# A change to a kernel

A Trainium2 kernel in raw Bass. Each change is traced through the code before it is run; then its result is given, and at the end why.

## The kernel

This version passes the check below. Parts that the changes do not touch are left out, as marked.

~~~python
from contextlib import ExitStack
import concourse.bass as bass
from concourse import mybir
F32 = mybir.dt.float32
F32R = mybir.dt.float32r
I32 = mybir.dt.int32
I16 = mybir.dt.int16
U16 = mybir.dt.uint16
U32 = mybir.dt.uint32
BF16 = mybir.dt.bfloat16
ALU = mybir.AluOpType
ACT = mybir.ActivationFunctionType
AX = mybir.AxisListType
ds = bass.ds
P = 128
NODES = 625
TILES = 5
FULL = TILES - 1
LAST = NODES - FULL * P
COLS = TILES * P
HALF = COLS // 2
EDGES = 10000
EDGE_ROWS = 125
EDGE_COLS = EDGES // EDGE_ROWS
RELS = 8
DIM = 768
KD = DIM // P
# ... lines 28 to 31 left out
GROUPS = RELS * TILES
# ... lines 33 to 39 left out
EXPERTS = 8
# ... lines 41 to 48 left out
SLOT_ROWS = 2 * P
CHOSEN = 2
MORE = NODES * CHOSEN // (SLOT_ROWS + 1)
XSLOTS = EXPERTS + MORE
CHOICES = TILES * CHOSEN
RING = 4
GHEADS, GCOL = 4, 256
# ... lines 56 to 61 left out
    def __init__(self, first, i=0, per=0):
# ... lines 63 to 68 left out
        self.eng, self.sem, self.before, self.n = eng, sem, 0, 0
    def step(self, ins):
        ins.then_inc(self.sem, 1)
        self.n += 1
# ... lines 73 to 75 left out
        self.start, self.per = self.before + self.n, per
        self.before, self.n = self.start + per * i, 0
    def leave(self, times):
        assert self.n == self.per, (self.n, self.per)
        self.before, self.n = self.start + self.per * times, 0
def build(nc, a, out):
    with ExitStack() as ctx:
        def dram(name, shape, dt):
            return nc.dram_tensor(name, shape, dt, kind="Internal").ap()
        def sem(name):
            return ctx.enter_context(nc.semaphore(name))
        def sems(name, n):
            return [sem(f"{name}{k}") for k in range(n)]
        def allocator(stack):
            def one(name, shape, dt):
                return stack.enter_context(nc.sbuf_tensor(name, shape, dt))
            def pair(name, shape):
                return one(name + "_hi", shape, F32R), one(name + "_lo", shape, F32R)
            return one, pair
# ... lines 95 to 100 left out
        XT = keep2("xt", [P, KD, COLS])
        raw = [keep(f"weight_raw{s}", [P, UNIT], F32) for s in range(2)]
        W = [keep2(f"weight{s}", [P, UNIT]) for s in range(2)]
        ident = keep("ident", [P, P], F32)
# ... lines 105 to 113 left out
        ps = ctx.enter_context(nc.psum_tensor("banks", [P, 8, BANK], F32))
# ... lines 115 to 129 left out
        with ExitStack() as here:
            srt, _ = allocator(here)
# ... lines 132 to 168 left out
        with ExitStack() as here:
            aj, _ = allocator(here)
# ... lines 171 to 187 left out
        with ExitStack() as here:
            ma, _ = allocator(here)
# ... lines 190 to 198 left out
        with ExitStack() as here:
            cs, _ = allocator(here)
# ... lines 201 to 212 left out
        with ExitStack() as here:
            g1, g12 = allocator(here)
# ... lines 215 to 218 left out
        with ExitStack() as here:
            g2, g22 = allocator(here)
            XT_more = g22("xt_more", [P, GAT1 // P - KD, COLS])
# ... lines 222 to 224 left out
            diag = [bias_row[0][:, 0:COLS], g2("diag", [P, COLS], F32)]
        late.close()
        with ExitStack() as here:
# ... lines 228 to 236 stand in the diff
            others = fe("others", [P, TILES, EXPERTS], F32)
            top = [fe(f"top{k}", [P, TILES, 8], F32) for k in range(CHOSEN)]
            top_at = [fe(f"top_at{k}", [P, TILES, 8], U32) for k in range(CHOSEN)]
            chosen = fe("chosen", [P, TILES, CHOSEN], F32)
            is_chosen = fe("is_chosen", [P, TILES, CHOSEN, EXPERTS], F32)
# ... lines 242 to 246 left out
            gate_of = fe("gate_of", [P, TILES, CHOSEN, EXPERTS], F32)
            gate = fe("gate", [P, TILES, CHOSEN], F32)
            before_e = fe("before_e", [P, P], F32)
            restart_e = fe("restart_e", [P, EXPERTS, CHOICES], F32)
            ones_e = fe("ones_e", [P, EXPERTS], F32)
            in_tile = fe("in_tile", [P, EXPERTS, CHOICES], F32)
            through = fe("through", [P, EXPERTS, CHOICES], F32)
            rank_of = fe("rank_of", [P, CHOICES, EXPERTS], F32)
            rank_e = fe("rank_e", [P, CHOICES], F32)
# ... lines 256 to 260 left out
            more_of = fe("more_of", [P, CHOICES, EXPERTS], F32)
            spill = fe("spill", [P, CHOICES], F32)
            is_more = fe("is_more", [P, CHOICES], F32)
            first_at = fe("first_at", [P, CHOICES], F32)
            place_f = fe("place_f", [P, CHOICES], F32)
            place = fe("place", [P, CHOICES], I32)
            past_e = fe("past_e", [1, MORE, EXPERTS], F32)
# ... lines 268 to 279 stand in the diff
                out_b = allocator(first)[0]("out_b", [EXPERTS, DIM], F32)
            hT = fe2("hT", [P, HC1, SLOT_ROWS])
        raw_ready = sems("raw_ready", 2)
# ... lines 283 to 288 left out
        vec_order = sem("vec_order")
        ln_var = sem("ln_var")
        ln_std = sem("ln_std")
        rows_ready = sem("rows_ready")
# ... lines 293 to 313 left out
        a_in = [sems(f"a_in{layer}_", 2) for layer in range(2)]
        a_ready = sems("a_ready", 2)
        cnt_full, cnt_used = sems("cnt_full", 2), sems("cnt_used", 2)
        agg_full, agg_val, agg_hi, agg_done = sems("agg_full", 2), sems("agg_val", 2), sems("agg_hi", 2), sems("agg_done", 2)
        tra_full, tra_used = sems("tra_full", 2), sems("tra_used", 2)
        ends = {e: sem(f"{e}_end") for e in ("pe", "act", "vec")}
# ... lines 320 to 325 stand in the diff
        comb_full = sem("comb_full")
        combT_ready = sem("combT_ready")
        in_b_full = sem("in_b_full")
# ... lines 329 to 334 left out
        slot_ready = [sems(f"slot_ready{n}_", 2) for n in range(2)]
        t_full = sems("t_full", 2)
        t_hi = sems("t_hi", 2)
        t_lo = sems("t_lo", 2)
        eraw_ready = [sems(f"eraw_ready{n}_", RING) for n in range(2)]
        e_hi = sems("e_hi", 2)
        e_lo = sems("e_lo", 2)
        e_used = sems("e_used", 2)
        h_full = sems("h_full", 2)
        h_act = sems("h_act", 2)
        h_lo = sems("h_lo", 2)
# ... lines 346 to 352 stand in the diff
        c_full, c_done = sem("c_full"), sem("c_done")
        gat_in = sems("gat_in", 2)
        late_in = sems("late_in", 2)
# ... lines 356 to 378 left out
        FFN_UNITS = [[(P, KD, HID0), (HP0, HC0, HID0B), (P, HB0, WCOL), (P, HB0, WCOL)],
                     [(P, KD, WCOL)] * 3 + [(P, HC1, YCOL1)] * 3]
        HIDDEN = [[(0, c * HP0, HP0, None, c, 0) for c in range(HC0)] + [(1, c * P, P, 0, HC0 + c, 1) for c in range(HB0)],
                  [(c // 3, c % 3 * P, P, None, c, 0) for c in range(HC1)]]
        OUTPUT = [(2, 2, WCOL, HB0, HC0), (3, 3, YCOL1, HC1, 0)]
        ROWS_AFTER = [0, 2]
# ... lines 385 to 391 stand in the diff
        out_rows = [x[:, :, :].rearrange("p k c -> p (k c)").bitcast(F32).rearrange("p (t d) -> p t d", t=TILES) for x in XT]
        LN_FFN, LN_IN1, LN_MIX_IN, LN_MIX_OUT, LN_GAT = [1, 7], 2, 3, 4, [5, 6]
        ROWS_0, ROWS_H, ROWS_FFN, ROWS_MIX_IN, ROWS_MIX_OUT, ROWS_H1 = 0, TILES, [2 * TILES, 6 * TILES], 3 * TILES, 4 * TILES, 5 * TILES
# ... lines 395 to 400 left out
        GAT = [(GHEADS, 1, KD), (1, DIM // GCOL, GAT1 // P)]
        FREE_A, FREE_B, FREE_C = 4, 2, 2
        FREE_AGG, FREE_TRA, FREE_CNT = 4, 2 * TILES, 2
        AGGS = 2 * KD
# ... lines 405 to 409 left out
        def mm3(pe, dst, s, m, start, stop, after=None):
            ins = pe.matmul(dst, s[0], m[0], start=start, stop=False)
            if after is not None:
                ins.then_inc(after, 1)
            pe.matmul(dst, s[0], m[1], start=False, stop=False)
            return pe.matmul(dst, s[1], m[0], start=False, stop=stop)
        def at(pair, *idx):
            return pair[0][idx], pair[1][idx]
        def unit_view(slot, k, n, rows=P):
# ... lines 419 to 421 left out
        def f32(ap):
            return ap.bitcast(F32)
# ... lines 424 to 429 left out
            for e in ends:
                eng.wait_ge(ends[e], n)
        def groups_of(kd):
# ... lines 433 to 438 stand in the diff
            with eng.Fori(0, XSLOTS // 2 - 1) as i:
                for b in range(2):
                    body(i, b, False)
            for b in range(2):
                body(XSLOTS // 2 - 1, b, b == 1)
        def cols_half(n):
            return slice((n % 2) * HALF, (n % 2 + 1) * HALF)
        def halves(ap):
            return ap.rearrange("p (h n) -> p h n", h=2)
        def wcols(c):
            return slice(c * WCOL, (c + 1) * WCOL)
        block = ctx.enter_context(nc.Block())
        @block.sync
        def _(sp):
# ... lines 453 to 461 left out
            def store():
                sp.dma_start(out[0:FULL * P, :].rearrange("(t p) d -> p t d", p=P), X[:, 0:FULL, :]).then_inc(stored, 16)
                sp.dma_start(out[FULL * P:NODES, :], X[0:LAST, FULL, :]).then_inc(stored, 16)
                sp.wait_ge(stored, 32)
            x = a["x"]
            sp.dma_start(X[:, 0:FULL, :], x[0:FULL * P, :].rearrange("(t p) d -> p t d", p=P)).then_inc(x_in, 16)
            sp.wait_ge(pad_zero, 1)
            sp.dma_start(X[0:LAST, FULL, :], x[FULL * P:NODES, :]).then_inc(x_in, 16)
# ... lines 470 to 544 left out
        def _(pool):
            def split(u, n, rows=P):
# ... lines 547 to 551 left out
                pool.tensor_tensor(hi, raw[s][0:rows, 0:n], zero_col[0:rows, :].broadcast_to([rows, n]), ALU.add).then_inc(hi_ready, 1)
# ... lines 553 to 558 left out
            pool.memset(X[:, FULL, :], 0.0).then_inc(pad_zero, 1)
            pool.memset(ident[:, :], 0.0).then_inc(consts, 1)
# ... lines 561 to 570 left out
            pool.iota(dst_iota[:, :], [[1, COLS]], base=0, channel_multiplier=0, allow_small_or_imprecise_dtypes=True).then_inc(consts, 1)
# ... lines 572 to 581 left out
            for j in range(PAIRS):
                for c in range(2):
                    split(Unit(U_MIX + 2 * j + c), KD * P * (2 - c))
                    while begun < min(EDGE_COLS, (2 * j + c + 1) * 8):
                        pool.indirect_dma_start(out=sorted_dram, out_offset=bass.IndirectOffsetOnAxis(ap=pos_i[:, begun:begun + 1], axis=0),
                                                in_=code_i[:, begun:begun + 1], in_offset=None).then_inc(scattered, 16)
# ... lines 588 to 593 left out
            def expert_splits(n):
# ... lines 595 to 597 left out
                pool.memset(restart_e[:, :, 1:CHOICES], 1.0).then_inc(consts, 1)
                pool.memset(restart_e[:, :, 0:1], 0.0).then_inc(consts, 1)
                pool.memset(before_e[:, :], 0.0).then_inc(consts, 1)
# ... lines 601 to 603 left out
                pool.sem_inc(e_lo[n], RING)
                units = FFN_UNITS[n]
                def low(i, b):
                    for c, (rows, k, cols) in enumerate(units):
                        s = (b * len(units) + c) % RING
                        hi, lo = at(W4[s], slice(0, rows), slice(0, k * cols))
# ... lines 610 to 613 left out
                for t in range(TILES):
                    rows = LAST if t == FULL else P
                    for k in range(CHOSEN):
                        j = t * CHOSEN + k
                        pool.indirect_dma_start(out=slot_rows_dram, out_offset=bass.IndirectOffsetOnAxis(ap=place[0:rows, j:j + 1], axis=0),
                                                in_=XE[0:rows, t, :], in_offset=None).then_inc(sent, 16)
                with pool.Fori(0, XSLOTS // 2) as i:
                    for b in range(2):
# ... lines 622 to 633 stand in the diff
            split_rest(U_MIX1, 4, 2, UNIT)
            split_rest(U_XL[0], GHEADS, 2, KD * GCOL)
            split_rest(U_XL[1], DIM // GCOL, 2, GAT1 // P * GCOL)
# ... lines 637 to 639 left out
        def _(act):
            def std_of(n):
                act.wait_ge(ln_var, TILES * (n + 1))
                act.activation(std[:, :], mv[:, :, 1], ACT.Sqrt, bias=eps_col[:, :]).then_inc(ln_std, 1)
            def transposes_hi(start, kd=KD):
                g = start
                for t in range(TILES):
                    for ks in groups_of(kd):
                        (into, k), n = chunk_of(ks[0]), len(ks)
# ... lines 649 to 658 left out
            act.dma_start(bias_row[0][:, :], a["L0_mix_b_qkv"][2 * DIM:3 * DIM].partition_broadcast(P)).then_inc(bias_in, 16)
            act.dma_start(bias_row[1][:, :], a["L0_mix_b_proj"].partition_broadcast(P)).then_inc(bias_in, 16)
# ... lines 661 to 664 left out
            act.dma_start(slot_rows_dram.rearrange("(s p) d -> p s d", p=P), zero_row[:, :].unsqueeze(1).broadcast_to([P, 2 * XSLOTS, DIM])).then_inc(cleared, 16)
# ... lines 666 to 670 left out
            with act.Fori(0, PAIRS) as j:
                for n in range(2):
                    act.wait_ge(A_full, 12 * j + 2 * n + 2)
                    act.activation(halves((qT, kT)[n][0][:, :]), ps[:, 2 * n:2 * n + 2, 0:HALF], ACT.Identity,
                                   bias=qk_bias[:, ds(n * KD + j, 1)]).then_inc(A_hi, 2)
# ... lines 676 to 679 left out
                for s in range(2):
# ... lines 681 to 686 left out
                    for n in range(2):
                        act.wait_ge(A_full, 12 * j + 4 * s + 2 * n + 6)
                        act.activation(halves(phi_qT[0][:, n, :]), ps[:, 2 * n:2 * n + 2, 0:HALF], ACT.Relu).then_inc(A_hi, 2)
# ... lines 690 to 696 left out
            act.dma_start(bias_row[0][:, :], a["L0_gnn_b1"].partition_broadcast(P)).then_inc(bias_in, 16)
            act.dma_start(bias_row[1][:, :], a["L0_gnn_b2"].partition_broadcast(P)).then_inc(bias_in, 16)
# ... lines 699 to 703 left out
            for layer in range(2):
# ... lines 705 to 708 left out
                act.sem_inc(a_ready[layer], FREE_BUF)
                with act.Fori(0, RELS // 2) as i:
                    for b in range(2):
# ... lines 712 to 714 left out
                        for n in range(AGGS):
                            act.wait_ge(agg_val[layer], FREE_AGG + AGGS * (2 * i + b) + n + 1)
                            act.activation(XT[0][:, n // 2, cols_half(n)], agg_f[n % 3][:, :], ACT.Copy).then_inc(agg_hi[layer], 1)
# ... lines 718 to 724 stand in the diff
                    act.dma_start(in_b_rows[m][0:EXPERTS * count, 0:width], src.rearrange("e (c p) -> (e c) p", p=width)).then_inc(gate_in, 16)
                std_of(LN_FFN[n])
                transposes_hi(TR_FFN[n])
                for m, (count, width) in enumerate(IN_B[n]):
                    act.wait_ge(in_b_full, 2 * n + m + 1)
                    act.activation(in_b[m][0:width, 0:EXPERTS * count], ps[0:width, 3 + m, 0:EXPERTS * count], ACT.Copy).then_inc(in_b_ready, 1)
# ... lines 731 to 737 stand in the diff
                def high(i, b, c):
                    u = (2 * i + b) * len(units) + c
                    s = (b * len(units) + c) % RING
# ... lines 741 to 747 left out
                def rows_hi(i, b):
                    for q in range(Q_T):
                        act.wait_ge(t_full[n], FREE_IN + 3 * (2 * i + b) + q + 1)
                        act.activation(XT[0][:, 2 * q:2 * q + 2, b * SLOT_ROWS:(b + 1) * SLOT_ROWS],
                                       ps[:, T_BANK + q, :].rearrange("p (k n) -> p k n", k=2), ACT.Copy).then_inc(t_hi[n], 1)
                def slot(i, b, last):
# ... lines 754 to 756 left out
                        rows_in(i + 1, b)
                    for v in range(len(units)):
                        for g, (unit, _, width, _, into, m) in enumerate(steps):
                            if unit != v:
                                continue
# ... lines 762 to 771 stand in the diff
                            high(i, b, v + AHEAD)
                    act.wait_ge(y_used[n], FREE_Y + 2 * OUTPUT[n][1] * (2 * i + b + 1))
                    act.dma_start(slot_at(slot_out_dram[n], i, b), y_rows[b][:, :, :]).then_inc(y_out[n][b], 16)
                for c in range(AHEAD):
                    high(0, 0, c)
                act.wait_ge(sent, 16 * CHOICES * (n + 1))
# ... lines 778 to 784 left out
            for t, name in ((in_gain, "ln_in_g"), (in_shift, "ln_in_b"), (out_gain, "ln_out_g"), (out_shift, "ln_out_b")):
                act.dma_start(t[:, :], a["L1_mix_" + name].partition_broadcast(P)).then_inc(mix_in, 16)
# ... lines 787 to 802 left out
            def gat(layer):
# ... lines 804 to 814 left out
                def weights_hi(g):
# ... lines 816 to 821 left out
                    act.activation(hi[:, FULL, :], ps[:, 5, 0:P], ACT.Copy).then_inc(pt_hi, 1)
                def exponentials(g):
                    act.wait_ge(e_ready, seen + g + 1)
                    act.activation(g_e[g % 2][:, :], g_e[g % 2][:, :], ACT.Exp, bias=g_neg[:, g % 2:g % 2 + 1]).then_inc(e_exp, 1)
# ... lines 826 to 837 left out
                for k, n in enumerate(("be", "br")):
                    act.dma_start(a_row[k][:, :], a[f"L1_gnn_{n}{layer + 1}"].partition_broadcast(P)).then_inc(late_in[layer], 16)
# ... lines 840 to 842 left out
            for k, n in enumerate(("L1_gnn_a_src1", "L1_gnn_a_dst1")):
                act.dma_start(a_row1[k][:, :], a[n].rearrange("h c -> (h c)").partition_broadcast(P)).then_inc(gat_in[0], 16)
            for n in row1:
                act.dma_start(row1[n][:, :], a[f"L1_gnn_{n}1"].partition_broadcast(P)).then_inc(gat_in[0], 16)
            gat(0)
            end_phase(act, "act", 11)
            for k, n in enumerate(("L1_gnn_a_src2", "L1_gnn_a_dst2")):
                act.dma_start(a_row2[k][:, :], a[n].rearrange("h c -> (h c)").partition_broadcast(P)).then_inc(gat_in[1], 16)
            act.dma_start(bias_row[0][:, :], a["L1_gnn_b2"].partition_broadcast(P)).then_inc(gat_in[1], 16)
            act.dma_start(bias_row[1][:, :], a["L1_gnn_g2"].partition_broadcast(P)).then_inc(gat_in[1], 16)
# ... lines 853 to 857 left out
        def _(vec):
# ... lines 859 to 888 left out
            def add_products(start, rows, bias=None, units=2, cols=WCOL):
                for j in range(units * TILES):
                    g = start + j
                    c, t = j // TILES, j % TILES
                    col = slice(c * cols, (c + 1) * cols)
                    vec.wait_ge(prod_full, g + 1)
                    vec.tensor_tensor(rows[:, t, col], ps[:, g % 8, 0:cols],
                                      rows[:, t, col] if bias is None else bias[:, col], ALU.add).then_inc(prod_used, 1)
# ... lines 897 to 929 left out
            every = [EDGE_ROWS, GROUPS, EDGE_COLS]
# ... lines 931 to 973 left out
            vec.sem_inc(A_done, FREE_A)
            vec.sem_inc(B_done, FREE_B)
            vec.sem_inc(C_done, FREE_C)
            with vec.Fori(0, PAIRS) as j:
# ... lines 978 to 982 left out
                for n in range(2):
# ... lines 984 to 986 left out
                    vec.tensor_tensor(v_f[:, t, :], ps[:, 4 + n, 0:w * P].rearrange("p (t d) -> p t d", t=w),
                                      bias_row[0][:, ds(j * P, P)].unsqueeze(1).broadcast_to([P, w, P]), ALU.add).then_inc(B_val, 1)
# ... lines 989 to 1009 left out
                vec.scalar_tensor_tensor(lo, ps[:, 6:8, 0:HALF], MIX0_SCALE, f32(hi), ALU.mult, ALU.subtract).then_inc(C_done, 2)
# ... lines 1011 to 1021 left out
            vec.sem_inc(slot_done, FREE_SUM)
            with vec.Fori(0, SLOTS // 2) as i:
# ... lines 1024 to 1030 left out
                for b in range(2):
# ... lines 1032 to 1035 left out
                    vec.tensor_tensor(block_of, block_of, ps[:, 2 * b:2 * b + 2, 0:HALF], ALU.add).then_inc(slot_done, 1)
# ... lines 1037 to 1043 left out
            for layer in range(2):
# ... lines 1045 to 1052 left out
                vec.sem_inc(cnt_used[layer], FREE_CNT)
                vec.sem_inc(agg_val[layer], FREE_AGG)
                vec.sem_inc(agg_done[layer], FREE_DONE)
                vec.sem_inc(tra_used[layer], FREE_TRA)
                with vec.Fori(0, RELS // 2) as i:
                    for b in range(2):
                        for n in range(2):
                            vec.wait_ge(cnt_full[layer], 4 * i + 2 * b + n + 1)
                            vec.tensor_scalar(cnt_m[:, n, :], ps[:, 6 + n, 0:HALF], 1.0, None, ALU.max).then_inc(cnt_used[layer], 1)
# ... lines 1062 to 1066 left out
                        for n in range(AGGS + 1):
                            if n < AGGS:
                                vec.wait_ge(agg_full[layer], FREE_BUF * AGGS + AGGS * (2 * i + b) + n + 1)
                                vec.wait_ge(agg_done[layer], AGGS * (2 * i + b) + n + 1)
                                vec.tensor_tensor(agg_f[n % 3][:, :], ps[:, n % 4, 0:HALF], inv[b][:, n % 2, :], ALU.mult).then_inc(agg_val[layer], 1)
                            if n > 0:
                                m = n - 1
                                vec.wait_ge(agg_hi[layer], AGGS * (2 * i + b) + m + 1)
                                vec.tensor_tensor(XT[1][:, m // 2, cols_half(m)], agg_f[m % 3][:, :], f32(XT[0][:, m // 2, cols_half(m)]),
# ... lines 1076 to 1083 left out
            def experts(n):
                normalise(LN_FFN[n], X, XE)
                transposes_lo(TR_FFN[n])
                vec.wait_ge(gate_in, 16 * (5 + 4 * n))
                order.step(vec.tensor_copy(gate_w[0][:, :, :], gate_raw[:, :, :]))
# ... lines 1089 to 1097 stand in the diff
                    order.wait()
                    vec.tensor_tensor(diff[:, :, :], scores[:, :, :], total[:, :].unsqueeze(2).broadcast_to(every), ALU.subtract).then_inc(gate_arg, 1)
                    vec.wait_ge(gate_exp, n + 1)
# ... lines 1101 to 1104 left out
                    order.step(vec.tensor_tensor(choice[:, :, :], expo[:, :, :], share[:, :].unsqueeze(2).broadcast_to(every), ALU.mult))
                    order.wait()
                values = (scores, choice)[n]
                vec.wait_ge(consts, 14 + 6 * (n + 1))
                for k in range(CHOSEN):
# ... lines 1110 to 1118 left out
                    ins = vec.tensor_tensor(is_chosen[:, :, k, :], chosen[:, :, k].unsqueeze(2).broadcast_to(every),
                                            iota_e[:, :].unsqueeze(1).broadcast_to(every), ALU.is_equal)
# ... lines 1121 to 1126 left out
                        ins.then_inc(chosen_ready, 1)
                if n == 0:
                    vec.tensor_tensor(diff[:, :, :], scores[:, :, :], top[0][:, :, 0].unsqueeze(2).broadcast_to(every), ALU.subtract).then_inc(gate_arg, 1)
# ... lines 1130 to 1136 stand in the diff
                order.wait()
                order.step(vec.tensor_scalar(need_e[:, :], through[:, :, CHOICES - 1], float(SLOT_ROWS - 1), None, ALU.add))
                order.step(vec.tensor_tensor(in_tile[:, :, :], through[:, :, :], in_tile[:, :, :], ALU.subtract))
                order.wait()
                order.step(vec.tensor_scalar(need_es[:, :], need_e[:, :], SLOT_ROWS.bit_length() - 1, None, ALU.arith_shift_right))
                order.step(vec.tensor_tensor(rank_of[:, :, :], ps[:, 1, 0:CHOICES * EXPERTS].rearrange("p (j e) -> p j e", e=EXPERTS),
                                             in_tile[:, :, :].rearrange("p e j -> p j e"), ALU.add))
# ... lines 1144 to 1167 left out
                vec.tensor_copy(place[:, :], place_f[:, :]).then_inc(placed, 1)
# ... lines 1169 to 1200 left out
                vec.tensor_copy(combT[:, 0:FULL * P], ps[0:EXPERTS, 5, 0:FULL * P]).then_inc(combT_ready, 1)
                vec.tensor_copy(combT[:, FULL * P:COLS], ps[0:EXPERTS, 6, 0:P]).then_inc(combT_ready, 1)
                add_products(PR_FFN[n], X)
                steps = HIDDEN[n]
                _, units, cols, _, _ = OUTPUT[n]
                def rows_lo(i, b):
                    for q in range(Q_T):
                        vec.wait_ge(t_hi[n], 3 * (2 * i + b) + q + 1)
                        hi, lo = at(XT, slice(None), slice(2 * q, 2 * q + 2), slice(b * SLOT_ROWS, (b + 1) * SLOT_ROWS))
# ... lines 1210 to 1217 stand in the diff
                    vec.wait_ge(y_out[n][b], 16 * i + 16)
                    for y in range(2 * units):
# ... lines 1220 to 1232 stand in the diff
                        order.step(vec.scalar_tensor_tensor(X[rows, t, :], out_rows[k][rows, t, :], gate[rows, t, k:k + 1], X[rows, t, :], ALU.mult, ALU.add))
                order.wait()
            experts(0)
# ... lines 1236 to 1265 left out
            vec.sem_inc(c_added, FREE_BUF)
# ... lines 1267 to 1272 left out
            for t in range(TILES):
                own = csum[:, t, t * P:(t + 1) * P]
                vec.tensor_tensor(own, own, ident[:, :], ALU.add).then_inc(c_added, 1)
# ... lines 1276 to 1282 left out
            def gat(layer):
# ... lines 1284 to 1288 left out
                width = units * GCOL
                def xl_chunk(h, u, t):
# ... lines 1291 to 1297 left out
                    for k in range(2):
                        sums = part_of[k][:, t, u:u + 1] if units > 1 else alpha[k][h % 2][:, t:t + 1]
                        col = slice((h * units + u) * GCOL, (h * units + u + 1) * GCOL)
# ... lines 1301 to 1305 left out
                def diagonal(h):
# ... lines 1307 to 1314 left out
                    for t in range(TILES):
                        vec.tensor_scalar(diag[layer][:, t * P:(t + 1) * P], ident[:, :], alpha[0][h % 2][:, t:t + 1], None, ALU.mult).then_inc(diag_ready, 1)
# ... lines 1317 to 1337 left out
                def weights_lo(g):
# ... lines 1339 to 1341 left out
                    vec.tensor_tensor(lo[:, FULL, :], ps[:, 5, 0:P], f32(hi[:, FULL, :]), ALU.subtract).then_inc(pt_done, 1)
# ... lines 1343 to 1374 left out
                bias, gain = (row1["b"], row1["g"]) if layer == 0 else bias_row
# ... lines 1376 to 1413 left out
        def _(pe):
# ... lines 1415 to 1427 left out
            def products(start, first, act_of, kd=KD, units=2, cols=WCOL):
                g = start
                for c in range(units):
                    pe.wait_ge(unit_ready, first + c + 1)
# ... lines 1432 to 1508 left out
            pe.sem_inc(slot_full, FREE_HOT)
# ... lines 1510 to 1519 left out
            for layer in range(2):
# ... lines 1521 to 1525 left out
                pe.sem_inc(agg_full[layer], FREE_BUF * AGGS)
                with pe.Fori(0, RELS // 2) as i:
                    for b in range(2):
# ... lines 1529 to 1543 left out
                        for c in range(2):
                            pe.wait_ge(unit_ready, U_REL[layer] + 4 * i + 2 * b + c + 1)
                            w = unit_view(c, KD, WCOL)
                            for t in range(TILES):
                                n = c * TILES + t
                                pe.wait_ge(tra_used[layer], FREE_TRA - 2 + 2 * TILES * (2 * i + b) + n + 1)
                                for k in range(KD):
                                    ins = mm3(pe, ps[:, 4 + n % 2, 0:WCOL], at(XT, slice(None), k, slice(t * P, (t + 1) * P)), at(w, slice(None), k),
                                              k == 0, k == KD - 1)
# ... lines 1553 to 1555 left out
            def experts(n):
                transposes(TR_FFN[n], XE, ROWS_FFN[n])
                pe.wait_ge(tr_done, TR_FFN[n] + SET)
                pe.wait_ge(gate_in, 16 * (5 + 4 * n))
                for m, (count, width) in enumerate(IN_B[n]):
# ... lines 1561 to 1576 stand in the diff
                    ins.then_inc(rank_full, 1)
                pe.wait_ge(comb_ready, n + 1)
                for t in range(TILES):
                    ins = pe.transpose(ps[0:EXPERTS, 5 + t // 4, (t % 4) * P:(t % 4 + 1) * P], comb[:, t, :], ident[:, :])
# ... lines 1581 to 1583 left out
                for j in range(2 * TILES):
                    pe.wait_ge(prod_used, PR_FFN[n] + j - 7)
                    c, t = j // TILES, j % TILES
                    pe.matmul(ps[:, (PR_FFN[n] + j) % 8, 0:WCOL], combT[:, t * P:(t + 1) * P], out_b[:, wcols(c)], start=True, stop=True).then_inc(prod_full, 1)
                pe.wait_ge(prod_used, PR_FFN[n] + SET)
                steps, sizes = HIDDEN[n], FFN_UNITS[n]
                first_y, units, cols, ks, first_h = OUTPUT[n]
                def rows_t(i, b):
                    pe.wait_ge(slot_ready[n][b], 16 * i + 16)
                    for q in range(Q_T):
                        pe.wait_ge(t_lo[n], 3 * (2 * i + b) + q + 1)
                        for k in range(2):
                            for half in range(2):
                                ins = pe.transpose(ps[:, T_BANK + q, (2 * k + half) * P:(2 * k + half + 1) * P],
                                                   slot_in[b][:, half, (2 * q + k) * P:(2 * q + k + 1) * P], ident[:, :])
                        ins.then_inc(t_full[n], 1)
                def slot(i, b, last):
                    def weights(u):
                        pe.wait_ge(e_lo[n], RING + (2 * i + b) * len(sizes) + u + 1)
                        rows, k, width = sizes[u]
                        return unit_view((b * len(sizes) + u) % RING, k, width, rows)
                    pe.wait_ge(t_lo[n], FREE_T + 3 * (2 * i + b + 1))
                    before_u = -1
                    for g, (u, col, width, src, _, _) in enumerate(steps):
                        done = 2 * len(steps) * i + b * len(steps)
                        after = None
                        if u != before_u:
                            after = e_used[n] if u > 0 else None
# ... lines 1612 to 1628 stand in the diff
                            w = weights(first_y + c)
                        pe.wait_ge(y_used[n], 2 * units * (2 * i + b) + y + 1)
                        for k in range(ks):
                            ins = mm3(pe, ps[:, 2 + half, 0:cols], at(hT, slice(None), first_h + k, slice(half * P, (half + 1) * P)),
                                      at(w, slice(None), k), k == 0, k == ks - 1, e_used[n] if k == 0 and half == 0 else None)
                        ins.then_inc(y_full[n], 1)
                    pe.drain().then_inc(e_used[n], 1)
                pe.sem_inc(e_used[n], RING)
                pe.sem_inc(t_full[n], FREE_IN)
# ... lines 1638 to 1758 left out
~~~

## The check

Each version is built for the chip and then run in the instruction-level simulator with its race detector on. The run must end, and the outputs must be finite and agree with the reference within bounds. A version can fail by a data race, a semaphore race, a deadlock, NaN or inf, wrong values, a read of memory that it has not written, or a refusal by the build. The simulator fills memory that was never written with NaN and refuses most reads of bytes that still belong to an earlier tile.

## Change 1, to the kernel above

~~~diff
--- before.py
+++ after.py
@@ -228,9 +228,8 @@
             fe, fe2 = allocator(here)
             raw_more = [fe(f"weight_raw{s}", [P, UNIT], F32) for s in range(2, RING)]
             W_more = [fe2(f"weight{s}", [P, UNIT]) for s in range(2, RING)]
-            gate_raw = fe("gate_raw", [P, KD, EXPERTS], F32)
             gate_w = fe2("gate_w", [P, KD, EXPERTS])
-            gate_b = fe("gate_b", [P, EXPERTS], F32)
+            gate_b = fe("gate_b", [EXPERTS, 1], F32)
             iota_e = fe("iota_e", [P, EXPERTS], F32)
             scores = fe("scores", [P, TILES, EXPERTS], F32)
             choice = fe("choice", [P, TILES, EXPERTS], F32)
@@ -268,12 +267,15 @@
             slot_expert_f = fe("slot_expert_f", [1, XSLOTS], F32)
             slot_expert = fe("slot_expert", [1, XSLOTS], I32)
             iota_m = fe("iota_m", [1, MORE], F32)
-            in_b_rows = [fe(f"in_b_rows{m}", [P, P], F32) for m in range(2)]
             in_b = [fe(f"in_b{m}", [P, EXPERTS * HC1], F32) for m in range(2)]
             slot_in = [fe(f"slot_in{s}", [P, 2, DIM], F32) for s in range(2)]
-            h_f = [fe(f"h_f{s}", [P, SLOT_ROWS], F32) for s in range(2)]
+            h_f = [fe(f"h_f{s}", [P, SLOT_ROWS], F32) for s in range(5)]
             with ExitStack() as first:
-                combT = allocator(first)[0]("combT", [EXPERTS, COLS], F32)
+                start = allocator(first)[0]
+                scoresT = start("scoresT", [EXPERTS, COLS], F32)
+                combT = start("combT", [EXPERTS, COLS], F32)
+                gate_raw = start("gate_raw", [P, KD, EXPERTS], F32)
+                in_b_rows = [start(f"in_b_rows{m}", [P, P], F32) for m in range(2)]
             y_rows = [bias_rows, fe("y_rows", [P, 2, DIM], F32)]
             with ExitStack() as first:
                 XE = allocator(first)[0]("xe_rows", [P, TILES, DIM], F32)
@@ -320,6 +322,7 @@
         gate_in = sem("gate_in")
         gate_split = sem("gate_split")
         gate_full = sem("gate_full")
+        scoresT_ready = sem("scoresT_ready")
         gate_arg = sem("gate_arg")
         gate_exp = sem("gate_exp")
         comb_ready = sem("comb_ready")
@@ -346,7 +349,7 @@
         y_full = sems("y_full", 2)
         y_used = sems("y_used", 2)
         y_out = [sems(f"y_out{n}_", 2) for n in range(2)]
-        back = sem("back")
+        back = sems("back", 2)
         mix_in, kv_rows, kv_full, norm_done = sem("mix_in"), sem("kv_rows"), sem("kv_full"), sem("norm_done")
         c_in = sems("c_in", 2)
         c_added = sem("c_added")
@@ -385,7 +388,9 @@
         IN_B = [[(HC0, HP0), (HB0, P)], [(HC1, P)]]
         Q_T = KD // 2
         T_BANK = 5
-        FREE_H, FREE_LO, FREE_Y, FREE_T, FREE_IN = 2, 2, 2, Q_T, 2 * Q_T
+        H_BANKS = (0, 1, 4)
+        FREE_H = FREE_LO = [5, 3]
+        FREE_Y, FREE_T, FREE_IN = 2, Q_T, 2 * Q_T
         AHEAD = RING - 1
         SPLITS = [XSLOTS * len(u) for u in FFN_UNITS]
         RAW4, W4 = raw + raw_more, W + W_more
@@ -433,6 +438,11 @@
             return [range(c, min(c + 3, kd)) for c in range(0, kd, 3)]
         def chunk_of(g):
             return (XT, g) if g < KD else (XT_more, g - KD)
+        def hidden_at(n, b, g, width):
+            s = (b * len(HIDDEN[n]) + g) % FREE_H[n]
+            per = 2 if n == 0 else 1
+            at_col = s % per * SLOT_ROWS
+            return ps[0:width, H_BANKS[s // per], at_col:at_col + SLOT_ROWS], h_f[s][0:width, :]
         def slot_at(base, i, b):
             return base[ds((2 * i + b) * SLOT_ROWS, SLOT_ROWS), :].rearrange("(h p) d -> p h d", p=P)
         def slot_pairs(eng, body):
@@ -622,12 +632,12 @@
                         low(i, b)
                 for b in range(2):
                     pool.wait_ge(y_out[n][b], 16 + 16 * (XSLOTS // 2))
-                for t in range(TILES):
-                    rows = LAST if t == FULL else P
-                    for k in range(CHOSEN):
+                for k in range(CHOSEN):
+                    for t in range(TILES):
+                        rows = LAST if t == FULL else P
                         j = t * CHOSEN + k
                         pool.indirect_dma_start(out=out_rows[k][0:rows, t, :], out_offset=None, in_=slot_out_dram[n],
-                                                in_offset=bass.IndirectOffsetOnAxis(ap=place[0:rows, j:j + 1], axis=0)).then_inc(back, 16)
+                                                in_offset=bass.IndirectOffsetOnAxis(ap=place[0:rows, j:j + 1], axis=0)).then_inc(back[k], 16)
             after_phase(pool, 7)
             expert_splits(0)
             pool.wait_ge(e_used[0], RING + SPLITS[0])
@@ -718,7 +728,7 @@
                 end_phase(act, "act", (5, 7)[layer])
             def experts(n, router_w, router_b, out_bias, in_biases):
                 act.dma_start(gate_raw[:, :, :], chunks(router_w)).then_inc(gate_in, 16)
-                act.dma_start(gate_b[:, :], router_b.partition_broadcast(P)).then_inc(gate_in, 16)
+                act.dma_start(gate_b[:, :], router_b.rearrange("(e o) -> e o", o=1)).then_inc(gate_in, 16)
                 act.dma_start(out_b[:, :], out_bias).then_inc(gate_in, 16)
                 for m, src in enumerate(in_biases):
                     count, width = IN_B[n][m]
@@ -731,7 +741,7 @@
                 act.wait_ge(gate_arg, n + 1)
                 act.activation(expo[:, :, :], diff[:, :, :], ACT.Exp).then_inc(gate_exp, 1)
                 act.wait_ge(in_b_ready, 2 + n)
-                act.sem_inc(h_act[n], FREE_H)
+                act.sem_inc(h_act[n], FREE_H[n])
                 act.sem_inc(y_out[n][0], 16)
                 act.sem_inc(y_out[n][1], 16)
                 steps, units = HIDDEN[n], FFN_UNITS[n]
@@ -762,10 +772,10 @@
                             at_step = 2 * len(steps) * i + b * len(steps) + g
                             act.wait_ge(h_lo[n], at_step + 1)
                             act.wait_ge(h_full[n], at_step + 1)
-                            bank = (b * len(steps) + g) % 2
+                            full, exact = hidden_at(n, b, g, width)
                             bias = in_b[m][0:width, ds(e * IN_B[n][m][0] + (g if m == 0 else g - IN_B[n][0][0]), 1)]
-                            act.activation(hT[0][0:width, into, :], ps[0:width, bank, 0:SLOT_ROWS], ACT.Gelu, bias=bias)
-                            act.activation(h_f[bank][0:width, :], ps[0:width, bank, 0:SLOT_ROWS], ACT.Gelu, bias=bias).then_inc(h_act[n], 1)
+                            act.activation(hT[0][0:width, into, :], full, ACT.Gelu, bias=bias)
+                            act.activation(exact, full, ACT.Gelu, bias=bias).then_inc(h_act[n], 1)
                         if v == ROWS_AFTER[n] and not last:
                             rows_hi(i + b, 1 - b)
                         if not (last and v + AHEAD >= len(units)):
@@ -1089,9 +1099,10 @@
                 order.wait()
                 vec.tensor_tensor(gate_w[1][:, :, :], gate_raw[:, :, :], f32(gate_w[0][:, :, :]), ALU.subtract).then_inc(gate_split, 1)
                 every = [P, TILES, EXPERTS]
-                vec.wait_ge(gate_full, n + 1)
-                order.step(vec.tensor_tensor(scores[:, :, :], ps[:, 0, 0:TILES * EXPERTS].rearrange("p (t e) -> p t e", t=TILES),
-                                             gate_b[:, :].unsqueeze(1).broadcast_to(every), ALU.add))
+                vec.wait_ge(gate_full, 2 * n + 1)
+                vec.tensor_scalar(halves(scoresT[:, :]), ps[0:EXPERTS, 0:2, 0:HALF], gate_b[:, :], None, ALU.add).then_inc(scoresT_ready, 1)
+                vec.wait_ge(gate_full, 2 * (n + 1))
+                order.step(vec.tensor_copy(scores[:, :, :], ps[:, 2, 0:TILES * EXPERTS].rearrange("p (t e) -> p t e", t=TILES)))
                 order.wait()
                 if n == 1:
                     order.step(vec.tensor_reduce(total[:, :], scores[:, :, :], AX.X, ALU.max))
@@ -1130,7 +1141,7 @@
                 by_expert = [P, CHOICES, EXPERTS]
                 flat = is_chosen[:, :, :, :].rearrange("p t k e -> p (t k) e")
                 vec.wait_ge(rank_full, 2 * (n + 1))
-                order.step(vec.tensor_copy(in_tile[:, :, :].rearrange("p e j -> p j e"), ps[:, 2, 0:CHOICES * EXPERTS].rearrange("p (j e) -> p j e", e=EXPERTS)))
+                order.step(vec.tensor_copy(in_tile[:, :, :].rearrange("p e j -> p j e"), ps[:, 7, 0:CHOICES * EXPERTS].rearrange("p (j e) -> p j e", e=EXPERTS)))
                 order.wait()
                 order.step(vec.tensor_tensor_scan(through[:, :, :].rearrange("p e j -> p (e j)"), restart_e[:, :, :].rearrange("p e j -> p (e j)"),
                                                   in_tile[:, :, :].rearrange("p e j -> p (e j)"), 0.0, ALU.mult, ALU.add))
@@ -1210,8 +1221,8 @@
                         vec.tensor_tensor(lo, ps[:, T_BANK + q, :].rearrange("p (k n) -> p k n", k=2), f32(hi), ALU.subtract).then_inc(t_lo[n], 1)
                 def slot(i, b, last):
                     for g, (unit, _, width, _, into, _) in enumerate(steps):
-                        vec.wait_ge(h_act[n], FREE_H + 2 * len(steps) * i + b * len(steps) + g + 1)
-                        vec.tensor_tensor(hT[1][0:width, into, :], h_f[(b * len(steps) + g) % 2][0:width, :], f32(hT[0][0:width, into, :]),
+                        vec.wait_ge(h_act[n], FREE_H[n] + 2 * len(steps) * i + b * len(steps) + g + 1)
+                        vec.tensor_tensor(hT[1][0:width, into, :], hidden_at(n, b, g, width)[1], f32(hT[0][0:width, into, :]),
                                           ALU.subtract).then_inc(h_lo[n], 1)
                         if unit == ROWS_AFTER[n] and unit != (steps + [(None,)])[g + 1][0] and not last:
                             rows_lo(i + b, 1 - b)
@@ -1220,13 +1231,13 @@
                         c, half = y // 2, y % 2
                         vec.wait_ge(y_full[n], 2 * units * (2 * i + b) + y + 1)
                         vec.tensor_copy(y_rows[b][:, half, c * cols:(c + 1) * cols], ps[:, 2 + y % 2, 0:cols]).then_inc(y_used[n], 1)
-                vec.sem_inc(h_lo[n], FREE_LO)
+                vec.sem_inc(h_lo[n], FREE_LO[n])
                 vec.sem_inc(t_lo[n], FREE_T)
                 vec.sem_inc(y_used[n], FREE_Y)
                 rows_lo(0, 0)
                 slot_pairs(vec, slot)
-                vec.wait_ge(back, 16 * CHOICES * (n + 1))
                 for k in range(CHOSEN):
+                    vec.wait_ge(back[k], 16 * TILES * (n + 1))
                     order.wait()
                     for t in range(TILES):
                         rows = slice(0, LAST if t == FULL else P)
@@ -1561,16 +1572,19 @@
                     pe.transpose(ps[0:width, 3 + m, 0:EXPERTS * count], in_b_rows[m][0:EXPERTS * count, 0:width],
                                  ident[0:EXPERTS * count, 0:EXPERTS * count]).then_inc(in_b_full, 1)
                 pe.wait_ge(gate_split, n + 1)
+                for c in range(2):
+                    for k in range(KD):
+                        ins = mm3(pe, ps[0:EXPERTS, c, 0:HALF], at(gate_w, slice(None), k), at(XT, slice(None), k, cols_half(c)), k == 0, k == KD - 1)
+                ins.then_inc(gate_full, 1)
+                pe.wait_ge(scoresT_ready, n + 1)
                 for t in range(TILES):
-                    for k in range(KD):
-                        ins = mm3(pe, ps[:, 0, t * EXPERTS:(t + 1) * EXPERTS], at(XT, slice(None), k, slice(t * P, (t + 1) * P)),
-                                  at(gate_w, slice(None), k), k == 0, k == KD - 1)
+                    ins = pe.transpose(ps[:, 2, t * EXPERTS:(t + 1) * EXPERTS], scoresT[:, t * P:(t + 1) * P], ident[0:EXPERTS, 0:EXPERTS])
                 ins.then_inc(gate_full, 1)
                 pe.wait_ge(chosen_ready, n + 1)
                 pe.wait_ge(masks, 3 + n)
                 flat = is_chosen[:, :, :, :].rearrange("p t k e -> p (t k e)")
                 per = CHOSEN * EXPERTS
-                for bank, mask in ((1, before_e), (2, None)):
+                for bank, mask in ((1, before_e), (7, None)):
                     for rows, col in ((P, slice(0, FULL * per)), (LAST, slice(FULL * per, TILES * per))):
                         m = f32(ones_r[0:rows, :]) if mask is None else mask[0:rows, :]
                         ins = pe.matmul(ps[:, bank, col], m, flat[0:rows, col], start=True, stop=True)
@@ -1612,17 +1626,17 @@
                             w, before_u = weights(u), u
                         rows, k_of, _ = sizes[u]
                         if src is not None and u != steps[g - 1][0]:
-                            pe.wait_ge(h_lo[n], FREE_LO + done + g)
+                            pe.wait_ge(h_lo[n], FREE_LO[n] + done + g)
                         pe.wait_ge(h_act[n], done + g + 1)
-                        bank = (b * len(steps) + g) % 2
+                        full, _ = hidden_at(n, b, g, width)
                         for k in range(k_of):
                             m = at(XT, slice(None), k, slice(b * SLOT_ROWS, (b + 1) * SLOT_ROWS)) if src is None else at(hT, slice(0, rows), src + k)
-                            ins = mm3(pe, ps[0:width, bank, 0:SLOT_ROWS], at(w, slice(None), k, slice(col, col + width)), m, k == 0, k == k_of - 1,
+                            ins = mm3(pe, full, at(w, slice(None), k, slice(col, col + width)), m, k == 0, k == k_of - 1,
                                       after if k == 0 else None)
                         ins.then_inc(h_full[n], 1)
                         if u == ROWS_AFTER[n] and u != (steps + [(None,)])[g + 1][0] and not last:
                             rows_t(i + b, 1 - b)
-                    pe.wait_ge(h_lo[n], FREE_LO + 2 * len(steps) * i + (b + 1) * len(steps))
+                    pe.wait_ge(h_lo[n], FREE_LO[n] + 2 * len(steps) * i + (b + 1) * len(steps))
                     for y in range(2 * units):
                         c, half = y // 2, y % 2
                         if half == 0:
~~~

### Trace

**1. Diff in order.**
- SBUF: `gate_raw` leaves the phase list, and `gate_b` becomes [8,1].
- SBUF: `in_b_rows` leaves the phase list and `h_f` grows from 2 to 5. A `first` stack before `y_rows` now holds `scoresT`, `combT`, `gate_raw` and two `in_b_rows`.
- Semaphores: `scoresT_ready` is new, and `back` becomes a pair.
- `H_BANKS=(0,1,4)` and `FREE_H=FREE_LO=[5,3]` arrive, and `hidden_at` maps a step to a PSUM half-bank and an `h_f` slot.
- Pool: the gather order is k then t, with `back[k]`.
- ACT: the router bias DMA has a new shape, `FREE_H[n]` is used, and Gelu goes through `hidden_at`.
- Vector: scores come from banks 0 and 1 into `scoresT`, then from bank 2. Rank counts come from bank 7, and the waits use `back[k]`.
- PE: transposed gate products, five small transposes, ranks in bank 7, and hidden products through `hidden_at`.

**2. Router scores.** Is each operand legal? `mm3(pe, ps[0:EXPERTS, c, 0:HALF], at(gate_w,...), at(XT,..., cols_half(c)))` has a stationary [128,8], a moving [128,320] and an output [8,320] of 1280 bytes, inside a 2 KiB bank. `tensor_scalar` reads one PSUM tensor, [8,2,320], with `gate_b` [8,1] as scalar, and writes SBUF of the same shape. The transposes put 5*8=40 columns in bank 2. The operands are legal.

**3. Router semaphores.** PE increments `gate_full` after both halves and again after the transposes. The Vector waits are 1 and 2 for n=0, then 3 and 4 for n=1. `scoresT_ready` reaches n+1 between them, so there is no cycle. `gate_in` still gets 3 DMAs plus 2 for n=0 and 3+1 for n=1, so totals 5 and 9 match `16 * (5 + 4 * n)`.

**4. Banks in the router.** Rank products write bank 1 after `chosen_ready`, which Vector gives after reading banks 0 and 1 into `scoresT` and bank 2 into `scores`. Bank 7 was used by row transposes, and PE waits `tr_done` for the whole set first. Later products reach bank 7 after `comb_ready`, issued after the rank read. Ordered.

**5. `back`.** For each k, five DMAs give 80. The wait is `16 * TILES * (n + 1)`, so 80 and 160. Both are full totals, so no partial count can satisfy them.

**6. The reused region before `y_rows`.** The `first` stack closes before `y_rows` is allocated, so its bytes are handed out again. The old stack held only `combT`, 640*4 = 2560 bytes per partition. The new one, as offsets from the stack start:
- `scoresT`: 0 to 2560
- `combT`: 2560 to 5120
- `gate_raw`: 6*8*4 = 192, to 5312
- `in_b_rows0`: 512, to 5824
- `in_b_rows1`: 512, to 6336

After the close, `y_rows` takes 2*768*4 = 6144 bytes, 0 to 6144. The very next allocation is `XE`, starting at 6144. The old file's lines 268 to 280 are contiguous (`combT` 276, `y_rows` 277, `XE` 279, `out_b` 280), so nothing hides between them. With released space reused in order, as this nesting intends, `in_b_rows1` bytes 6144 to 6336 lie on the first 192 bytes of `XE`. Those are `in_b_rows[1]` columns 80 to 127 and `XE[:, 0, 0:48]`. All sizes are multiples of 64, so small padding does not obviously part them.

**7. Are the two live together?** For n=0, `IN_B[0]` has the entry `(HB0, P)` for m=1. ACT issues `act.dma_start(in_b_rows[m][0:EXPERTS * count, 0:width], ...)` with width 128, so columns 80 to 127 of the first 8*HB0 partitions are written. Vector runs `normalise(LN_FFN[n], X, XE)` first in `experts`, and PE transposes `XE` by `transposes(TR_FFN[n], XE, ...)`. Only afterwards does PE read `in_b_rows[m]`.

**8. Does anything order DMA and Vector write?** ACT issues the bias DMAs and then calls `std_of(LN_FFN[n])`. At best `ln_std` shows the DMAs were issued, since ACT does not wait on `gate_in`. A DMA's data is known to have landed only at its full semaphore count, and issuing it earlier promises nothing, as the DMA page of the Trainium skill states. Vector's printed `vec.wait_ge(gate_in, 16 * (5 + 4 * n))` stands after `normalise` and `transposes_lo`. `normalise`'s body is left out, but a `gate_in` wait inside it would be redundant with this one. The DMA write and the Vector write of the same bytes are thus unordered on the printed lines.

**9. If one happened to finish first.** DMA first: `XE` overwrites 48 bias columns before PE transposes them, giving wrong biases. `XE` first: the DMA destroys 48 normalised features while PE's reads of `XE`, before its `gate_in` wait, race with it. Neither order yields intact data. For n=1 `IN_B[1]` uses only m=0, which ends at 5824, inside `y_rows`.

**10. Hidden ring counts.** ACT at step q waits `h_lo` q+1 with credit 5 or 3, so the same slot's last user has finished. PE's `h_act` wait does the same. For n=1, HC1 comes in three units of three, nine steps; 18 is divisible by 3. HC0 and HB0 are left out, so divisibility by 5 for n=0 is not shown.

**11. Hidden banks, n=0.** Slots 0 and 1 are columns 0:256 and 256:512 of bank 0. With credit 5, PE's wait `h_act >= 2` for step 1 passes before ACT has read step 0. So PE may write bank 0 while ACT's Gelu reads its other half on the same partitions. Does disjointness of columns save it? The Trainium skill's PSUM page says the collision goes by bank and 32-partition quadrant, disjoint columns included. The old alternation of banks kept them apart, so this is a second conflict, met later. For n=1 each slot has its own bank.

**12. Bank 4 reuse.** The `in_b` transpose into bank 4 is copied out before `act.wait_ge(in_b_ready, 2 + n)` and the credit, so that one is safe.

**13. Weighing.** The overlap of `in_b_rows[1]` with `XE` comes at the start of the first expert phase and exists on every schedule. The half-bank sharing follows in the slot loop and is of the same kind. Wrong values would follow only if the detector reported neither. The expected first failure is a data race between the input-bias DMA and Vector's writes of `xe_rows`.

Verdict before the run: it fails with a data race (chance of passing: 5 in 100).

### Result

The version failed with a data race.

~~~text
RaceCondition: Single-core race (core 0)
WRITE(xe_rows) without proper synchronization with prior op WRITE(in_b_rows1) that updates gate_in to 80, but this WRITE only waited on gate_in >= 0. The prior op is SDMA packets on HWDGE queue of Activation (qActDynamicHW) engines 0,1,2,3,4,5,6,7,8,9,10,11 (#13 on engine 0).
Prior Instruction I-1991 : ACT DMACopy out=[dt.float32@in_b_rows1_set:[[128, 24], [1, 128]]] in=[dt.float32@L0_ffn_b2_in_set:[[128, 24], [1, 128]]] queue=qActDynamicHW mode=Copy oob_is_err=True cce_op=AluOpType.bypass single_packet=False ant_dge_precooked=True  update:S[gate_in]+=16
Current Instruction I-4777 : DVE TensorScalarPtr wait:S[vec_order]>=77 out=[dt.float32@xe_rows_set:[[3840, 128], [1, 768]]] in=[dt.float32@x_rows_set:[[3840, 128], [1, 768]], dt.float32@mean_var_set:[[10, 128], [1, 1]], dt.float32@rstd_set:[[5, 128], [1, 1]]] op0=AluOpType.subtract reverse0=False op1=AluOpType.mult reverse1=False apply_transpose=False is_tensor_scalar_addr=False is_scalar_tensor_tensor=False is_tensor_tensor_scan=False negate_second_output=False  update:S[rows_ready]++1
~~~

## Trying a fix

Steps 6 to 8 found it: `in_b_rows1`, whose DMA brings `gate_in` to 80, overlaps `xe_rows`, written with `gate_in` >= 0. One buffer serving `scoresT` and `combT` shortens the stack to 3776 bytes. Step 11's half-bank sharing needs separate banks and an earlier `h_act` limit.

~~~diff
--- before.py
+++ after.py
@@ -274,5 +274,5 @@
                 start = allocator(first)[0]
                 scoresT = start("scoresT", [EXPERTS, COLS], F32)
-                combT = start("combT", [EXPERTS, COLS], F32)
+                combT = scoresT
                 gate_raw = start("gate_raw", [P, KD, EXPERTS], F32)
                 in_b_rows = [start(f"in_b_rows{m}", [P, P], F32) for m in range(2)]
@@ -441,7 +441,5 @@
         def hidden_at(n, b, g, width):
             s = (b * len(HIDDEN[n]) + g) % FREE_H[n]
-            per = 2 if n == 0 else 1
-            at_col = s % per * SLOT_ROWS
-            return ps[0:width, H_BANKS[s // per], at_col:at_col + SLOT_ROWS], h_f[s][0:width, :]
+            return ps[0:width, H_BANKS[s % 3], 0:SLOT_ROWS], h_f[s][0:width, :]
         def slot_at(base, i, b):
             return base[ds((2 * i + b) * SLOT_ROWS, SLOT_ROWS), :].rearrange("(h p) d -> p h d", p=P)
@@ -1628,5 +1626,5 @@
                         if src is not None and u != steps[g - 1][0]:
                             pe.wait_ge(h_lo[n], FREE_LO[n] + done + g)
-                        pe.wait_ge(h_act[n], done + g + 1)
+                        pe.wait_ge(h_act[n], FREE_H[n] - (2, 3)[n] + done + g + 1)
                         full, _ = hidden_at(n, b, g, width)
                         for k in range(k_of):
~~~

`in_b_rows1` now ends at 3776, inside the 6144 bytes of `y_rows`. Vector writes `combT` only after `gate_full` shows the `scoresT` transposes done. For n=0 the banks run 0, 1, 4, 0, 1, so a bank returns after two steps at the earliest; PE now waits for that step's ACT read. The five `h_f` slots stay. The main risks are a step count of n=0 not divisible by 5 and a fault in left-out lines. Chance of passing: 85 in 100.

The patched version passed the check.

The run confirms that the build and the race detector accept the shorter stack; it was the simulator's, not a chip's. The stack edit cures the race. The bank mapping and the `h_act` limit were not tested alone. For n=0 that limit orders slots 2, 3 and 4 more than their banks need.

## Why change 1 failed

The deciding rule, from the DMA page of the Trainium skill, is that a DMA's data has landed only at the full semaphore count, and Vector's printed wait for that count comes after `normalise`. Before the change `in_b_rows` came from `fe` and shared no bytes with `xe_rows`; that allocation protected it. A chip would be harmed: nothing orders the two writes, PE reads `in_b_rows` after `XE` is written, and the `sent` DMAs read `XE` later still.

The trace in hindsight. The forecast was right. Step 6 decided it, and steps 7 and 8 added the missing wait; these hold. The 24 partitions of the message are 8*HB0, so HB0 = 3.

Step 4 (bank 7's earlier use) and step 8 (the body of `normalise`) rested on left-out lines; the message settles step 8. Step 10's divisibility by 5 stays open on the printed lines, since HC0 is not printed, and the patched version still relies on it.

Step 11's second fault, PE writing one half of bank 0 while ACT reads the other, was never run without the first. The patched version lacks it: neighbouring steps of n=0 use different banks, and PE waits until ACT has read the step two before.

To carry over. When tensors move into a stack that closes before later allocations, add up the stack in bytes against each tensor that follows. For every tensor reached, check in each phase that its first write is ordered, directly or through another engine, after the last use of the old one, and, where the phase comes again (here `experts` for n=0 and n=1), that the old one's next write is ordered after the new one's last use. Where a DMA fills the old one, that order must include the DMA's completion, here its full count; the count alone does not cover the reads that follow it.
